# A change to a kernel

A Trainium2 kernel in raw Bass. Each change is traced through the code before it is run; then its result is given, and at the end why.

## The inputs

From the reference program:

~~~python
kernel_name = 'mk_flamingo_gated_d4_seqx_r4_f0add8'
~~~

The reference program's inputs, by name, type and shape:

~~~text
x: float32 [8, 256, 256]
ctx_768: float32 [8, 77, 192]
mask_BxS_bf1: bool [8, 256]
mask_BxS2_bf1: bool [8, 77]
g_xattn: float32 [4]
g_ffn: float32 [4]
L0_xattn_Wq: float32 [256, 128]
L0_xattn_Wk: float32 [192, 128]
L0_xattn_Wv: float32 [192, 256]
L0_xattn_W_film_in: float32 [256, 512]
L0_xattn_b_film_in: float32 [512]
L0_xattn_W_film_out: float32 [256, 512]
L0_xattn_b_film_out: float32 [512]
L0_xattn_g_norm_in: float32 [256]
L0_xattn_b_norm_in: float32 [256]
L0_xattn_g_norm_out: float32 [256]
L0_xattn_b_norm_out: float32 [256]
L0_xattn_g_ffn: float32 [256]
L0_xattn_b_ffn: float32 [256]
L0_xattn_W1: float32 [256, 1024]
L0_xattn_b1: float32 [1024]
L0_xattn_W2: float32 [1024, 256]
L0_xattn_b2: float32 [256]
L0_xattn_log_dt: float32 [256]
L0_xattn_A_re: float32 [256, 64]
L0_xattn_A_im: float32 [256, 64]
L0_xattn_C_re: float32 [256, 64]
L0_xattn_C_im: float32 [256, 64]
L0_xattn_D_skip: float32 [256]
L0_xattn_mod_gate: float32 []
L0_ffn_w_router: float32 [256, 8]
L0_ffn_w1: float32 [8, 256, 1024]
L0_ffn_b1: float32 [8, 1024]
L0_ffn_w2: float32 [8, 1024, 256]
L0_ffn_b2: float32 [8, 256]
L1_xattn_w_q: float32 [256, 1024]
L1_xattn_w_k: float32 [192, 1024]
L1_xattn_w_v: float32 [192, 1024]
L1_xattn_w_out: float32 [1024, 256]
L1_xattn_b_out: float32 [256]
L1_ffn_W1: float32 [8, 256, 1024]
L1_ffn_b1: float32 [8, 1024]
L1_ffn_W2: float32 [8, 1024, 256]
L1_ffn_b2: float32 [8, 256]
L1_ffn_Wr: float32 [256, 8]
L1_ffn_br: float32 [8]
L2_xattn_Wq: float32 [256, 1024]
L2_xattn_Wk: float32 [192, 1024]
L2_xattn_Wv: float32 [192, 1024]
L2_xattn_Wout: float32 [1024, 256]
L2_xattn_bout: float32 [256]
L2_ffn_router_w: float32 [8, 256]
L2_ffn_gate_w: float32 [8, 704, 256]
L2_ffn_up_w: float32 [8, 704, 256]
L2_ffn_down_w: float32 [8, 256, 704]
L3_xattn_Wq: float32 [256, 512]
L3_xattn_Wk: float32 [192, 512]
L3_xattn_Wv: float32 [192, 512]
L3_xattn_Wo: float32 [512, 256]
L3_xattn_bo: float32 [256]
L3_ffn_Wg: float32 [16, 256]
L3_ffn_We_gate: float32 [16, 128, 256]
L3_ffn_We_up: float32 [16, 128, 256]
L3_ffn_We_down: float32 [16, 256, 128]
L3_ffn_Ws_gate: float32 [512, 256]
L3_ffn_Ws_up: float32 [512, 256]
L3_ffn_Ws_down: float32 [256, 512]
L3_ffn_Wsg: float32 [1, 256]
~~~

## The kernel

This version passes the check below. Parts that the changes do not touch are left out, as marked.

~~~python
import math
from contextlib import ExitStack
import concourse.bass as bass
from concourse import mybir
F32 = mybir.dt.float32
F16 = mybir.dt.float16
U32 = mybir.dt.uint32
U8 = mybir.dt.uint8
ALU = mybir.AluOpType
ACT = mybir.ActivationFunctionType
X = mybir.AxisListType.X
P = 128
B, S, D = 8, 256, 256
NT = B * S // P
KD = D // P
G, DV = 77, 192
KC, CP = 2, DV // 2
GA = B * G
# ... lines 19 to 29 left out
CAPACITY = int(1.5 * B * S * 2 / 8)
# ... lines 31 to 46 left out
def build(nc, a, out):
    ctx = ExitStack()
    with ctx:
# ... lines 50 to 54 left out
        xT = sb("xT", [P, 2, KD, B * S], F16)
# ... lines 56 to 87 left out
        arena = sb("arena", [P, ARENA])
        ps = ctx.enter_context(nc.psum_tensor("ps", [P, 8, 512], F32))
        kdram = nc.dram_tensor("s4_kernel", [D, S], F32, kind="Internal").ap()
        xnd = nc.dram_tensor("normed_rows", [B * S, D], F32, kind="Internal").ap()
        xacc = nc.dram_tensor("residual_rows", [B * S + TROWS, D], F32, kind="Internal").ap()
# ... lines 93 to 303 left out
        class Route:
# ... lines 305 to 386 left out
            def tiles(self):
# ... lines 388 to 398 left out
                if layer == 1:
                    dve.tensor_scalar(den[:, 2:3], den[:, 1:2], 2.0 * B * S + 0.5, None, ALU.is_lt)
# ... lines 401 to 601 left out
        NCH = B * S // TOK
# ... lines 603 to 773 left out
        class Sorted:
# ... lines 775 to 868 left out
            def sp_part(self, sp, hook):
                sp.wait_ge(s_end[2], self.norm.stage)
                sp.dma_start(xacc[0:B * S].rearrange("(t p) d -> p t d", p=P), x[:]).then_inc(s_xac, 16)
                if self.layer == 0:
                    sp.dma_start(xacc[B * S:B * S + TROWS].rearrange("(t p) d -> p t d", p=P), x[:, 0:2, :]).then_inc(s_xac, 16)
# ... lines 874 to 1200 left out
                    act.wait_ge(s_xr[r], self.stored(s_ - 2))
                act.activation(self.ysb[:, r].rearrange("p k d -> p (k d)"), ps[:, 4 + r, :], ACT.Copy).then_inc(self.s_y, 1)
            def dve_part(self):
                self.walk(self.dve_turn, self.dve_up, nothing)
            def dve_turn(self, s_):
                r = s_ % 2
                dve.wait_ge(self.s_th, self.T0 + s_ + 1)
                dve.tensor_tensor(self.xe[:, r, 1, :], ps[:, 6 + r, :], self.xe[:, r, 0, :], ALU.subtract).then_inc(self.s_tl, 1)
            def dve_up(self, s_):
                r = s_ % self.R
                hf = ps[:, r, 2 * P:4 * P]
                dve.wait_ge(self.s_act, self.U0 + s_ + 1)
                dve.scalar_tensor_tensor(hf, hf, INV, self.hf[:, r, :], ALU.mult, ALU.mult).then_inc(self.s_upfree, 1)
                dve.wait_ge(self.s_hhi, self.U0 + s_ + 1)
                dve.tensor_tensor(self.hh[:, r, 1, :], hf, self.hh[:, r, 0, :], ALU.subtract).then_inc(self.s_h, 1)
            def combine(self, c):
                dve.wait_ge(self.s_rows[c], self.moved[c % 2] + 16 * 12 + 128)
                for j in range(2):
                    for t in range(4 * c, 4 * c + 4):
                        m = dve.scalar_tensor_tensor(x[:, t, :], self.yv[:, j, t, :], self.route.w2[:, t, j:j + 1],
                                                     x[:, t, :], ALU.mult, ALU.add)
                    dve.drain()
                m.then_inc(self.s_h, 1)
        def fits_of(eng, layer):
            return eng.value_load(fits[0:1, layer:layer + 1], min_val=0, max_val=1)
        class Attn:
            def __init__(self, name, jobq, jobk, inner, dh, layer, merged, before=None):
                self.name, self.jobq, self.jobk = name, jobq, jobk
                self.inner, self.dh, self.layer, self.merged = inner, dh, layer, merged
                self.NC = inner // P
                self.hpc = P // dh
                self.H = inner // dh
                self.scale = dh ** -0.5
                ar = Area()
                self.q = ar.f16(2, self.NC, S)
                self.o = ar.f16(2, self.NC, S)
                ar.at = max(ar.at, LEAD)
                if merged:
                    self.k = ar.f16(2, self.NC, GA)
                    self.v = ar.f16(2, 5, inner)
                    self.pr = ar.f32(2, 2, GA)
                    self.G = self.H
                    self.kc = [P] * 4 + [GA - 4 * P]
                    self.NB = 5
                else:
                    self.k = ar.f16(2, self.NC, 2 * G)
                    self.v = ar.f16(2, inner)
                    self.pr = ar.f32(2, 2, 4, G)
                    self.G = self.NC // 2
                    self.NB = 4
                self.hl = ar.f16(2, 2, 2, self.NB * P)
                self.pT = ar.f16(2, 2, self.NB, S)
                self.mx = ar.f32(2, 2, 4)
                self.sm = ar.f32(2, 2, 4)
                assert ar.at <= YSB
                n = name
                self.s_pf = sem(n + "_proj_full")
                self.s_ph = sem(n + "_proj_hi")
                self.s_pfree = credit(n + "_proj_free", 4)
                self.s_sf = sem(n + "_scores_full")
                self.cex = 2 if merged else 4
                self.s_ar = sem(n + "_exp_arg")
                self.s_ex = credit(n + "_exp_done", self.cex)
                self.s_p = sem(n + "_norm_ready")
                self.s_hi = sem(n + "_probs_hi")
                self.s_lo = sem(n + "_probs_lo")
                self.s_tr = before.s_tr if before else [sem(f"probs_transposed{k}") for k in range(2)]
                self.tr0 = before.tr0 + 16 * B * before.G if before else 0
                self.s_z = None if merged else sem(n + "_zero_ready")
                self.s_half = sem(n + "_half_done") if merged else None
                self.plan()
            def events(self, T):
                G_, last = self.G, B * self.G
                b, g = divmod(T, G_)
                ev = []
                if 0 <= T - 1 < last:
                    ev.append(("norm",) + divmod(T - 1, G_))
                if T < last:
                    ev.append(("scores", b, g))
                if 0 <= T - 1 < last:
# ... lines 1281 to 1287 stand in the diff
                    if not self.merged and pg % 2 == 1 and pb + 1 < B:
                        ev.append(("v", pb + 1, pg // 2))
                if T < last and b + 1 < B and not self.merged:
# ... lines 1291 to 1296 stand in the diff
                    elif g == 0 and b > 0:
                        ev.append(("q", b, G_ // 2 - 1))
                return ev
            def uses_first(self, T):
                ev = self.events(T)
                if self.merged or self.G == 2 or any(e[0] == "out" for e in ev):
                    return ev
                return [e for e in ev if e[0] in ("pv", "v", "q", "k")] + [e for e in ev if e[0] not in ("pv", "v", "q", "k")]
            def plan(self):
                G_ = self.G
                if self.merged:
                    self.first = [("kv", 0, e) for e in range(2 * self.NC + 10)]
                else:
                    self.first = [("k", 0, e) for e in range(self.NC // 4)] + \
                                 [("v", 0, e) for e in range(self.inner // 512)]
                self.first += [("q", 0, e) for e in range(self.NC // 2)]
                self.lead = [e for e in self.first if e[0] != "q" and (e[0] != "kv" or e[2] < 2 * self.NC)]
                self.tail = [e for T in range(B * G_, B * G_ + 4) for e in self.events(T)]
                self.tail_act = [e for T in range(B * G_, B * G_ + 4) for e in self.uses_first(T)]
                bodies = [[e for T in range(b * G_, (b + 1) * G_) for e in self.events(T)] for b in range(B)]
                self.bodies_act = [[e for T in range(b * G_, (b + 1) * G_) for e in self.uses_first(T)] for b in range(B)]
                rel = [[(k, b - n, g) for k, b, g in body] for n, body in enumerate(bodies)]
                self.bodies = bodies
                self.h = next(h for h in range(B) if rel[h] == rel[B - 2])
                assert all(r == rel[self.h] for r in rel[self.h:B - 1])
                self.use, self.high = {}, {}
                n_use = 0
                self.pad = -sum(k in ("k", "v", "q", "out") or (k == "pv" and not self.merged) or k == "pvhalf"
                                for k, b, g in bodies[self.h]) % 4
                for k, b, g in self.first + [e for x_ in bodies for e in x_] + self.tail:
                    if k in ("kv", "k", "v", "q", "out") or k == "pvhalf" or (k == "pv" and not self.merged):
                        key = (k, b, g) if k != "pvhalf" else ("pv", b, g + 1)
                        self.use[key] = n_use
                        n_use += self.count(key)
                        if k != "out":
                            self.high[key] = len(self.high)
                self.su = self.use["pv", 3, 1] - self.use["pv", 2, 1]
                self.sh = self.high["pv", 3, 1] - self.high["pv", 2, 1]
                assert self.su % 4 == 0
            def walk(self, fori, eng):
                on_act = isinstance(eng, AttnACT)
                bodies, tail = (self.bodies_act, self.tail_act) if on_act else (self.bodies, self.tail)
                for e in self.first[len(self.lead):]:
                    eng.event(*e, 0)
                for body in bodies[:self.h]:
                    for e in body:
                        eng.event(*e, 0)
                with fori(0, B - 1 - self.h) as i:
                    for e in bodies[self.h]:
                        eng.event(*e, i)
                for e in bodies[B - 1] + tail:
                    eng.event(*e, 0)
            def half(self, T, i):
                return T // 2 + 1 + i * (self.G // 2)
            def count(self, key):
                return 1 + self.pad if key[0] == "out" and key[2] == 1 else 1
            def u(self, key, i):
                return self.use[key] + self.su * i
            def bank(self, key):
                return 4 + self.use[key] % 4
            def entry(self, k, b, e, i):
                if k == "q":
                    return self.q_entries(b + i)[e]
                kv = self.kv_entries(b + i)
                return kv[e] if k in ("kv", "k") else kv[self.NC // 4 + e]
            def heads(self, r, half):
                return self.hl[:, r, :, half, :].rearrange("p t (h k) -> p t h k", h=4)[:, :, :, 0:G]
            def wq(self, h, k, c):
                w = wsp[:, self.jobq % 2, h]
                return w[:, k * self.inner + c * P:k * self.inner + (c + 1) * P]
            def wo(self, h, c):
                at = KD * self.inner + c * D
                return wsp[:, self.jobq % 2, h, at:at + D]
            def koff(self):
                return 2048 if self.jobk == self.jobq else 0
            def wk(self, h, k, c):
                at = self.koff() + k * self.inner + c * P
                return wsp[0:CP, self.jobk % 2, h, at:at + P]
            def wv(self, h, k, c0, n):
                at = self.koff() + KC * self.inner + k * self.inner + c0
                return wsp[0:CP, self.jobk % 2, h, at:at + n]
            def kv_entries(self, i):
                r = []
                if self.merged:
                    for c in range(self.NC):
                        for half in range(2):
                            n0 = half * (GA // 2)
                            def fill(bk, c=c, n0=n0):
                                for k in range(KC):
                                    m = mm3(ps[:, bk, 0:GA // 2], lambda h: self.wk(h, k, c),
                                            lambda h: ctxs[:, h, k, n0:n0 + GA // 2], k == 0, k == KC - 1)
                                return m
                            r.append((fill, [(lambda bk: ps[:, bk, 0:GA // 2],
                                              lambda h, c=c, n0=n0: self.k[:, h, c, n0:n0 + GA // 2], 0.5 * INV)]))
                    for kc, rows in enumerate(self.kc):
                        for half in range(2):
                            def fill(bk, kc=kc, rows=rows, half=half):
                                for k in range(KC):
                                    m = mm3(ps[0:rows, bk, :], lambda h: ctxs[:, h, k, kc * P:kc * P + rows],
                                            lambda h: self.wv(h, k, half * 512, 512), k == 0, k == KC - 1)
                                return m
                            r.append((fill, [(lambda bk, rows=rows: ps[0:rows, bk, :],
# ... lines 1399 to 1423 left out
            def q_entries(self, i):
                r = []
                for c0 in range(0, self.NC, 2):
# ... lines 1427 to 1432 left out
                    r.append((fill, [(lambda bk: ps[:, bk, :],
                                      lambda h, c0=c0: self.q[:, h, c0:c0 + 2, :].rearrange("p c n -> p (c n)"),
                                      (-3.0 if self.merged else -1.0) * self.scale * INV)]))
                return r
        class AttnPE:
            def __init__(self, A):
                self.A = A
            def event(self, k, b, g, i):
                A = self.A
                T, U = b * A.G + g + i * A.G, b * A.G + g
# ... lines 1443 to 1445 left out
                elif k == "scores":
                    need = A.use["q", b, g // 2 if A.merged else g]
                    if not A.merged:
# ... lines 1449 to 1451 left out
                elif k in ("pvhalf", "pv"):
                    key = ("pv", b, g + (k == "pvhalf"))
                    pe.wait_ge(A.s_tr[g % 2], A.tr0 + 32 * A.half(U, i))
                    if k == "pvhalf" or not A.merged:
                        pe.wait_ge(A.s_pfree, A.u(key, i) + 1)
                    if not A.merged and g % 2 == 0:
# ... lines 1458 to 1469 left out
            def scores(self, T, g):
                A = self.A
                for t in range(2):
                    pe.wait_ge(A.s_ex, 2 * T + t + 1)
                    if A.merged:
# ... lines 1475 to 1485 left out
            def pv(self, g, bk, k):
                A = self.A
                if A.merged:
# ... lines 1489 to 1502 left out
        class AttnACT:
            def __init__(self, A):
                self.A = A
            def event(self, k, b, g, i):
# ... lines 1507 to 1514 left out
                elif k == "scores":
                    for t in range(2):
                        act.wait_ge(A.s_ar, 2 * T + t + 1)
                        if A.merged:
# ... lines 1519 to 1528 left out
                elif k == "norm":
# ... lines 1530 to 1532 left out
                    if A.merged:
# ... lines 1534 to 1538 left out
        class AttnDVE:
            def __init__(self, A):
                self.A = A
            def event(self, k, b, g, i):
# ... lines 1543 to 1554 left out
                elif k == "low":
                    if A.merged:
# ... lines 1557 to 1573 left out
            def maxima(self, T, g, r):
                A = self.A
                for t in range(2):
                    dve.wait_ge(A.s_sf, 2 * T + t + 1)
                    if A.merged:
# ... lines 1579 to 1583 left out
            def norm(self, T, r):
                A = self.A
                dve.wait_ge(A.s_ex, 2 * T + 2 + A.cex)
                if A.merged:
# ... lines 1588 to 1596 left out
        class AttnSP:
            def __init__(self, A, sp):
                self.A, self.sp = A, sp
            def run(self, between):
                A, sp = self.A, self.sp
                for T in range(B * A.G):
                    r = T % 2
                    if T >= 2:
                        b, g = divmod(T - 2, A.G)
                        if A.merged and g % 2 == 0:
# ... lines 1607 to 1614 left out
        def odrain(A):
            def f(g):
                c0 = g - 1 if A.merged else 2 * g
# ... lines 1618 to 1621 left out
        def attn_lead(A):
# ... lines 1623 to 1628 left out
            def act_part():
                if not A.merged:
# ... lines 1631 to 1633 left out
            def dve_part():
                if not A.merged:
# ... lines 1636 to 1642 left out
        def attn_stage(A, stage):
            def pe_part():
                if not A.merged:
# ... lines 1646 to 1652 left out
            def dve_part():
                if not A.merged:
# ... lines 1655 to 1830 left out
        spec = L0.f32(2, 2, B, D)
# ... lines 1832 to 1848 left out
        class Attn0:
            def __init__(self):
# ... lines 1851 to 1862 left out
                self.mb = ar.f32(B, G)
# ... lines 1864 to 1883 left out
            def walk(self, fori, step, kernel=nothing):
# ... lines 1885 to 1887 left out
                with fori(0, B - 2) as i:
                    step(i + 1, True, True, True)
                step(B - 1, True, True, False)
                step(B, True, False, False)
# ... lines 1892 to 2106 left out
        class Conv:
            PAIRS = B // 2
# ... lines 2109 to 2448 left out
        def _(sp):
# ... lines 2450 to 2484 left out
            for step_ in STREAM:
# ... lines 2486 to 2491 left out
                elif isinstance(step_, Attn):
# ... lines 2493 to 2503 left out
                    assert len(beside) <= step_.G * B // (1 if step_ is a3 else 2)
# ... lines 2505 to 2608 left out
def kernel(**inputs):
# ... lines 2610 to 2671 left out
    return c(res.results[0]["out_x"].transpose(1, 0, 2).reshape(B, S, D))
~~~

## The check

Each version is built for the chip and then run in the instruction-level simulator with its race detector on. The run must end, and the outputs must be finite and agree with the reference within bounds. A version can fail by a data race, a semaphore race, a deadlock, NaN or inf, wrong values, a read of memory that it has not written, or a refusal by the build. The simulator fills memory that was never written with NaN and refuses most reads of bytes that still belong to an earlier tile.

## Change 1, to the kernel above

~~~diff
--- before.py
+++ after.py
@@ -1281,7 +1281,7 @@
                     ev.append(("low",) + divmod(T - 1, G_))
                 if T >= G_ + 3 and T % G_ == 3 % G_:
                     ob = (T - 3) // G_ - 1
-                    ev += [("out", ob, 0), ("out", ob, 1)]
+                    ev += [("out", ob, 0), ("out", ob, 1)] if self.merged else [("out", ob, 1)]
                 if 0 <= T - 3 < last:
                     pb, pg = divmod(T - 3, G_)
                     ev.append(("pvhalf" if self.merged and pg % 2 == 0 else "pv", pb, pg))
@@ -1291,6 +1291,8 @@
                     ev.append(("q", b + 1, g))
                     if g % 2 == 1:
                         ev.append(("k", b + 1, g // 2))
+                if not self.merged and T >= G_ + 2 and T % G_ == 2 % G_:
+                    ev.append(("out", (T - 2) // G_ - 1, 0))
                 if T < last and self.merged and g % 2 == 0:
                     if g > 0 and b + 1 < B:
                         ev.append(("q", b + 1, g // 2 - 1))
~~~

### Trace

1. Hunk 1, `events`: when not merged, the slot `T >= G_ + 3`, `T % G_ == 3 % G_` yields only `("out", ob, 1)`; merged keeps both. Hunk 2: after the `q` and `k` events of slot T, with `T >= G_ + 2` and `T % G_ == 2 % G_`, `("out", (T - 2) // G_ - 1, 0)` is appended. Touched: event order on PE, ACT and DVE, the `use` and `high` numbers, banks 4 to 7, `s_pfree`, `s_pf`, and the buffer `o`.

2. Is every out issued once, for the right batch? `G = NC // 2`, and `uses_first` treats 2 apart; take G=4 and G=2. For G=4, T=6 gives out(0,0) and T=7 gives out(0,1). T=18 gives out(3,0). T=34 gives out(7,0), T=35 gives out(7,1), both inside the tail 32..35. For G=2, T=4 gives out(0,0), T=5 out(0,1); T=18 and 19 give batch 7, inside 16..19. Coverage is complete.

3. Does out(0,0) precede its last pv? pv at slot T is T-3. For G=4, T=6 holds pv(0,3), and the new out is appended after it. For G=2, T=4 holds pv(0,1), again first. The program order holds.

4. Do use numbers move? G=4, old: T=6 has pv(0,3), v, q = p, p+1, p+2; T=7 has out0 = p+3, out1 = p+4. New: pv, v, q, out0 in T=6, then out1 in T=7: the same numbers. G=2: T=4 has pv, v, q, then out0; formerly out0 came first in T=5, with no other use between. In the tail, T=34 has pv(7,3) then out(7,0), again identical. So `use`, `bank` and `high` keep every value.

5. Body period: for G=4 a body holds 4 q, 2 k, 2 v, 4 pv, 2 out = 14, so `pad` is 2 and the stride is 16; for G=2 it is 8, pad 0. Both outs lie in the same body: b=1 for T=6,7 and b=2 for T=4,5. Hence `rel` still repeats from the same h, and the assert and `su % 4 == 0` hold.

6. The pad sits on out1. With out1 at use u, the next pv is u+3 and waits `s_pfree >= u+4`; with the credit of 4 that asks for u frees, everything before out1. Use u-1, which is out0, shares that bank and is covered. Nothing changes here.

7. ACT order changes silently: `uses_first` returns `ev` unsorted if any event is "out". For G=4, T=6 was sorted pv, v, q first; now ACT runs norm(5), scores(6), then pv, v, q. Can this cycle? norm on ACT follows DVE's norm, whose exp count is from slot 5. The exps of slot 6 follow DVE maxima, fed by PE scores of slot 6, issued before PE pv. PE scores wait `s_ex >= 2T+t+1` with credit 4, so on slot 4's exps. No edge points to later work. `high` order among pv, v, q is unchanged, so `s_ph` counts stay aligned.

8. Could PE block at the earlier out0? It needs `o` of pv(0,3), whose drain on ACT and DVE belongs to the same slot, before out0 in both lists. That drain needs norm, scores and low of slot 6, fed by PE work already issued. DVE then drains out0 before maxima(7); PE issues out0 before scores(7). The orders agree. In the tail the argument is the same with fewer events.

9. Is `o` overwritten too soon? Its next writer is the drain of pv(1,0), at T=7 for G=4, after out1 in PE order, and matmuls complete in order by the Trainium skill's TensorE page. For G=2, pv(1,0) is at T=5, after out(0,1). The overwrite remains behind both reads.

10. The out branch of PE, the ACT and DVE event bodies and the SP waits are left out. The printed uses go by `use` keys, by `2 * T` and by `half`, none of which shift. A wait for `o` placed on out0 would still cover out1, as out0 remains first.

11. Merged attention: hunk 1 keeps its pair and hunk 2 is barred by `not self.merged`.

12. The riskiest access is out0's read of `o` right after pv(0,3); unchanged use numbers and the drain's place before it on each engine close it. The forecast is a pass, with the unprinted waits as residual risk.

Verdict before the run: it passes the check (chance of passing: 86 in 100).

### Result

The version passed the check. It also gave the right result on a Trainium2 chip.

## Why change 1 passed

A near version failed with a data race:

~~~text
RaceCondition: Single-core race (core 0)
READ(arena) without proper synchronization with prior op WRITE(arena) which is Activation instruction #931, but this READ is only synchronized with Activation instructions through #922.
Prior Instruction I-24639 : ACT Activation wait:S[a1_proj_full]>=26 out=[dt.float16@arena_set+4096:[[46800, 128], [1, 512]]] in=[dt.float32@ps_set+2560:[[4096, 128], [1, 512]], 0, 1, 0] func=ActivationFunctionType.Copy  update:S[a1_proj_hi]++1
[cut]
~~~

From that version to this one:

~~~diff
--- before.py
+++ after.py
@@ -1282,9 +1282,5 @@
                 if T >= G_ + 3 and T % G_ == 3 % G_:
                     ob = (T - 3) // G_ - 1
-                    ev.append(("out", ob, 0))
-                    if self.merged:
-                        ev.append(("out", ob, 1))
-                if not self.merged and T >= G_ + 4 and T % G_ == 4 % G_:
-                    ev.append(("out", (T - 4) // G_ - 1, 1))
+                    ev += [("out", ob, 0), ("out", ob, 1)] if self.merged else [("out", ob, 1)]
                 if 0 <= T - 3 < last:
                     pb, pg = divmod(T - 3, G_)
@@ -1296,4 +1292,6 @@
                     if g % 2 == 1:
                         ev.append(("k", b + 1, g // 2))
+                if not self.merged and T >= G_ + 2 and T % G_ == 2 % G_:
+                    ev.append(("out", (T - 2) // G_ - 1, 0))
                 if T < last and self.merged and g % 2 == 0:
                     if g > 0 and b + 1 < B:
@@ -1316,6 +1314,6 @@
                 self.first += [("q", 0, e) for e in range(self.NC // 2)]
                 self.lead = [e for e in self.first if e[0] != "q" and (e[0] != "kv" or e[2] < 2 * self.NC)]
-                self.tail = [e for T in range(B * G_, B * G_ + 5) for e in self.events(T)]
-                self.tail_act = [e for T in range(B * G_, B * G_ + 5) for e in self.uses_first(T)]
+                self.tail = [e for T in range(B * G_, B * G_ + 4) for e in self.events(T)]
+                self.tail_act = [e for T in range(B * G_, B * G_ + 4) for e in self.uses_first(T)]
                 bodies = [[e for T in range(b * G_, (b + 1) * G_) for e in self.events(T)] for b in range(B)]
                 self.bodies_act = [[e for T in range(b * G_, (b + 1) * G_) for e in self.uses_first(T)] for b in range(B)]
~~~

`o` is allocated once: the leading 2 in `self.o = ar.f16(2, self.NC, S)` must be the high and low halves, as it is for `q`. So `out` of one batch must read it before the next batch's `pv` 0 is drained into it. This version keeps `("out", ob, 1)` at `T % G_ == 3 % G_`, ahead of the `pv` append in that slot, and moves only out 0 earlier, behind the last `pv`.

The near version put out 1 at `T % G_ == 4 % G_`. With G_ = 4 the use numbers are 0 to 7 in `first`, 8 to 14 in slots 0 to 3, 15 to 23 in slots 4 to 6, then out(0,0) = 24 and pv(1,0) = 25. The named write waits `S[a1_proj_full]>=26` and reads `ps_set+2560`, which is bank 5 = 4 + 25 % 4. It is the drain of pv(1,0). Its target, `arena_set+4096`, is where `o` begins if the area starts at 0 and NC is 8. The READ is likely out(0,1), one slot later, ordered only through Activation #922. It would also meet batch 1's values. The rule, one live batch in `o`, comes from the code; the message confirms the pair's write.

The trace in hindsight. The forecast was right. Step 9 decided it: pv(1,0) falls at T=7 for G=4 and T=5 for G=2, in each case after out 1 in program order. That is exactly the order the near version broke. The use numbers of step 4, the 14 and 8 uses of step 5, and the credit sum of step 6 all recount. Steps 7, 8 and 10 leaned on left-out lines: the drain bodies, and the wait on `o` in the `out` branch. The pass settles for this version that the earlier out 0 meets no cycle and that its wait on `o` is sufficient. Step 12 named out 0's early read as the riskiest place; the near version's failure shows the other side, out 1 against the next batch's `pv`, as the tight one.

To carry over. When an event that reads a single-buffered tile moves between slots of a software pipeline, number the slots and check that it stays after the last write of its own batch and before the first write of the next.
